# A change to a kernel

A Trainium2 kernel in raw Bass. Each change is traced through the code before it is run; then its result is given, and at the end why.

## The inputs

From the reference program:

~~~python
kernel_name = 'mk_prb_d1_jaxref_r8_880fde'
_drawn_inputs = setup_inputs
def setup_inputs(seed: int=0):
    np.random.seed(seed)
    _w = jnp.asarray
    def _L0_attn_setup():
        import jax, jax.numpy as jnp
        import numpy as np
        N_HEADS = 16
        D_HEAD = 128
        D_MODEL = 256
        MAXLEN = 256
        key = jax.random.key(seed)
        ks = jax.random.split(key, 9)
        b, t = (2, 256)
        hd = N_HEADS * D_HEAD
        init = 0.02
        return {'x': jax.random.normal(ks[0], (b, t, D_MODEL), dtype=jnp.float32), 'Wq': jax.random.normal(ks[1], (D_MODEL, hd), dtype=jnp.float32) * init, 'bq': jnp.zeros((hd,), dtype=jnp.float32), 'Wk': jax.random.normal(ks[2], (D_MODEL, hd), dtype=jnp.float32) * init, 'bk': jnp.zeros((hd,), dtype=jnp.float32), 'Wv': jax.random.normal(ks[3], (D_MODEL, hd), dtype=jnp.float32) * init, 'bv': jnp.zeros((hd,), dtype=jnp.float32), 'Wo': jax.random.normal(ks[4], (hd, D_MODEL), dtype=jnp.float32) * init, 'bo': jnp.zeros((D_MODEL,), dtype=jnp.float32)}
    _L0_attn_in = _L0_attn_setup()
    def _L0_ffn_setup():
        import jax, jax.numpy as jnp
        import numpy as np
        TOPK = 6
        CAP = 128
        ROUTE_SCALE = 1.0
        key = jax.random.key(seed)
        k = jax.random.split(key, 6)
        B, T, C = (2, 256, 256)
        E, H, HS = (64, 32, 64)
        std = 0.01
        return {'x': jax.random.normal(k[0], (B, T, C), jnp.float32), 'w_gate': jax.random.normal(k[1], (C, E), jnp.float32) * std, 'w_shared_up': jax.random.normal(k[2], (C, 2 * HS), jnp.float32) * std, 'w_shared_down': jax.random.normal(k[3], (HS, C), jnp.float32) * std, 'w_up': jax.random.normal(k[4], (E, C, 2 * H), jnp.float32) * std, 'w_down': jax.random.normal(k[5], (E, H, C), jnp.float32) * std}
    _L0_ffn_in = _L0_ffn_setup()
    _d = {'L0_attn_x': _L0_attn_in['x'], 'L0_attn_Wq': _L0_attn_in['Wq'], 'L0_attn_bq': _L0_attn_in['bq'], 'L0_attn_Wk': _L0_attn_in['Wk'], 'L0_attn_bk': _L0_attn_in['bk'], 'L0_attn_Wv': _L0_attn_in['Wv'], 'L0_attn_bv': _L0_attn_in['bv'], 'L0_attn_Wo': _L0_attn_in['Wo'], 'L0_attn_bo': _L0_attn_in['bo'], 'L0_ffn_w_gate': _L0_ffn_in['w_gate'], 'L0_ffn_w_shared_up': _L0_ffn_in['w_shared_up'], 'L0_ffn_w_shared_down': _L0_ffn_in['w_shared_down'], 'L0_ffn_w_up': _L0_ffn_in['w_up'], 'L0_ffn_w_down': _L0_ffn_in['w_down']}
    _x0 = _d['L0_attn_x']
    _d['L0_attn_x'] = jax.random.normal(jax.random.fold_in(jax.random.key(seed), 1), (4, 1024, 256), dtype=_x0.dtype)
    del _x0
    return _d
def setup_inputs(seed=0):
    import zlib
    import numpy as np
    out = dict(_drawn_inputs(seed))
    spreads = {'L0_attn_bq': (0.0, 0.8),
     'L0_attn_bk': (0.0, 0.8),
     'L0_attn_bv': (0.0, 0.1),
     'L0_attn_bo': (0.0, 0.1)}
    factors = {'L0_attn_Wq': 8.0,
     'L0_attn_Wk': 8.0,
     'L0_ffn_w_gate': 8.0,
     'L0_ffn_w_shared_up': 8.0,
     'L0_ffn_w_shared_down': 8.0,
     'L0_ffn_w_up': 8.0,
     'L0_ffn_w_down': 8.0}
    for name, (base, spread) in spreads.items():
        noise = np.random.default_rng([zlib.crc32(name.encode()), seed]).standard_normal(out[name].shape)
        drawn = base * np.exp(spread * noise) if base else spread * noise
        out[name] = jnp.asarray(drawn.astype(out[name].dtype))
    for name, factor in factors.items():
        out[name] = (out[name] * factor).astype(out[name].dtype)
    return out
~~~

## The kernel

This version passes the check below. Parts that the changes do not touch are left out, as marked.

~~~python
from contextlib import ExitStack
import concourse.bass as bass
from concourse import mybir
F32 = mybir.dt.float32
BF16 = mybir.dt.bfloat16
F16 = mybir.dt.float16
RMAX = bass.bass_isa.ReduceOp.max
U32 = mybir.dt.uint32
ALU = mybir.AluOpType
ACT = mybir.ActivationFunctionType
AX = mybir.AxisListType
P = 128
TOPK = 6
# ... lines 14 to 20 left out
def causal_attention_with_moe(nc, x, Wq, bq, Wk, bk, Wv, bv, Wo, bo, w_gate, w_sup, w_sdown, w_up, w_down, out):
    B, T, C = x.shape
# ... lines 23 to 27 left out
    NT = B * T // P
    TB = T // P
    TPH = T // H
    E = w_gate.shape[1]
    HE = w_down.shape[1]
    HS = w_sdown.shape[0]
    G4 = 4
    NG = NT // G4
    EG = 4
    SLOTS = E * CAP
    assert C == 256 and T == 1024 and H == 16 and E == 64 and EG * HE == P and H * D == HD
    xn_d = nc.dram_tensor("xn_rows", (NT * P, C), F32, kind="Internal").ap()
    xnT_d = nc.dram_tensor("xn_columns", (P, 2, KC, NT * P), F16, kind="Internal").ap()
    routed_d = nc.dram_tensor("routed", (P, NT, C), F32, kind="Internal").ap()
# ... lines 42 to 45 left out
    wup_v = w_up.rearrange("(g e) (k p) n -> g p e k n", e=EG, p=P)
    wdn_v = w_down.rearrange("(g e) h c -> g (e h) c", e=EG)
    with ExitStack() as ctx:
        def sb(name, shape, dt=F32):
            return ctx.enter_context(nc.sbuf_tensor(name, shape, dt))
        def sem(name):
            return ctx.enter_context(nc.semaphore(name))
        ctx.enter_context(nc.allow_non_contiguous_dma("small bias columns and weight slices"))
        resid = sb("resid", [P, NT, C])
        cvec = sb("cvec", [P, C])
        ident = sb("ident", [P, P])
# ... lines 57 to 67 left out
        slot_idx = sb("slot_idx", [P, NT, TOPK], U32)
        gate_w = sb("gate_w", [P, NT, TOPK])
        hold_v = sb("hold_v", [P, 3])
        hold_a = sb("hold_a", [P, 3])
        hold_p = sb("hold_p", [P, 2])
        stage_x = sb("stage_x", [P, 2, C])
        stage_i = sb("stage_i", [P, 2, TOPK], U32)
        stage_w = sb("stage_w", [P, 2, TOPK])
        got = sb("got", [P, 2, TOPK, C])
# ... lines 77 to 87 left out
        held = sem("held")
# ... lines 89 to 101 left out
        z_step = sem("z_step")
        top_step = sem("top_step")
        z_read = sem("z_read")
        hs_step = sem("hs_step")
        hs_ready = sem("hs_ready")
        ht_done = sem("ht_done")
        ht_ready = sem("ht_ready")
# ... lines 109 to 114 stand in the diff
        route_ready = sem("route_ready")
        zero_stored = sem("zero_stored")
        xT_in = sem("xT_in")
        q_done = sem("q_done")
        k_done = sem("k_done")
        qf_ready = sem("qf_ready")
        q_ready = sem("q_ready")
# ... lines 122 to 149 left out
        scattered = sem("scattered")
# ... lines 151 to 163 left out
        eo_a = sem("eo_a")
        eo_d = sem("eo_d")
        eo_stored = sem("eo_stored")
# ... lines 167 to 169 left out
        routed_ready = sem("routed_ready")
# ... lines 171 to 174 left out
        def psb(name, shape, dt=F32):
            return pro.enter_context(nc.sbuf_tensor(name, shape, dt))
        stats = psb("stats", [P, NT, 6])
        mean = psb("mean", [P, NT])
        var = psb("var", [P, NT])
        tmp_a = psb("tmp_a", [P, NT])
        tmp_b = psb("tmp_b", [P, NT])
        std = psb("std", [P, NT])
        xn = psb("xn", [P, G4, C])
        xnt = psb("xnt", [P, KC, G4 * P])
        xnth = psb("xnth", [P, 2, KC, G4 * P], F16)
        work = psb("work", [P, 4 * NT * E])
        stg = [work[:, 0:2 * NT * E], work[:, 2 * NT * E:]]
        bvB = psb("bvB", [P, H, P])
        absmax = psb("absmax", [P, 4])
        biasmax = psb("biasmax", [P, 2])
        bound = psb("bound", [P, 4])
        bounds = psb("bounds", [P, 4])
        expo_u = psb("expo_u", [P, 4], U32)
        expo = psb("expo", [P, 4])
        sinv_u = psb("sinv_u", [P, 4], U32)
        scale_u = psb("scale_u", [P, 4], U32)
        w_gs = psb("w_gs", [P, KC, E + 2 * HS])
        w_sd = psb("w_sd", [2 * HS, C])
        z = psb("z", [P, G4, E])
        v8 = psb("v8", [P, G4, 8])
        i8 = psb("i8", [P, G4, 8], U32)
        sg = psb("sg", [P, G4, HS])
        sh = psb("sh", [P, G4, HS])
        hsT = psb("hsT", [2 * HS, 2 * P])
        v8all = psb("v8all", [P, NT, 8])
        i8all = psb("i8all", [P, NT, 8])
        zeros = psb("zeros", [P, 4 * C])
        bvT = psb("bvT", [P, H])
        iota_e = psb("iota_e", [P, E])
        slot0 = psb("slot0", [P, E])
        tri = psb("tri", [P, P], BF16)
# ... lines 212 to 217 stand in the diff
        pro.close()
        xT = sb("xT", [P, 2, KC, T], F16)
        qf = sb("qf", [P, T])
        qT = sb("qT", [P, 2, 2, T], F16)
        kT = sb("kT", [P, 2, 2, T], F16)
        vh = sb("vh", [P, 2, 2, TB * D], F16)
        nmax0 = sb("nmax0", [P, TB])
# ... lines 225 to 234 left out
        ex = sb("ex", [P, 2, EG, C])
        exT = sb("exT", [P, 2, EG, KC, P])
        eup = sb("eup", [P, 2, EG, KC, 2 * HE])
        edn = sb("edn", [P, 2, C])
        eg = sb("eg", [P, 2, EG, HE])
        eh = sb("eh", [P, 2, EG, HE])
        ehT = sb("ehT", [P, 2, P])
        eo = sb("eo", [P, 2, EG, C])
# ... lines 243 to 261 left out
        def _(sp):
            sp.dma_start(resid[:, 0:NT // 2, :], x_v[:, 0:NT // 2, :]).then_inc(x_in, 16)
            sp.dma_start(resid[:, NT // 2:, :], x_v[:, NT // 2:, :]).then_inc(x_in, 16)
            sp.dma_start(w_gs[:, :, 0:E], w_gate.rearrange("(k p) n -> p k n", p=P)).then_inc(w_in, 16)
            sp.dma_start(w_gs[:, :, E:], w_sup.rearrange("(k p) n -> p k n", p=P)).then_inc(w_in, 16)
# ... lines 267 to 274 left out
            with sp.Fori(0, NG) as g:
                sp.wait_ge(xn_ready, G4 * g + G4)
                sp.dma_start(xn_d.rearrange("(t p) c -> p t c", p=P)[:, bass.ds(g * G4, G4), :], xn[:]).then_inc(xn_stored, 16)
                sp.wait_ge(xn_low, KC * g + KC)
                for n in range(2):
                    sp.dma_start(xnT_d[:, n, :, bass.ds(g * (G4 * P), G4 * P)], xnth[:, n, :, :]).then_inc(xt_stored, 16)
# ... lines 281 to 285 left out
            sp.wait_ge(xt_stored, 32 * NG)
# ... lines 287 to 294 left out
            sp.wait_ge(scattered, 16 * TOPK * NT)
            sp.wait_ge(y_added, TB * H + 1)
            rows_v = disp_d.rearrange("(g e p) c -> p g e c", e=EG, p=P)
            up_v = w_up.rearrange("e (k p) n -> p e k n", p=P)
            down_v = w_down.rearrange("(g e) h c -> (e h) g c", e=EG)
            def load_experts(g, first):
                for u in range(2):
                    if not first:
                        sp.wait_ge(et_done, 2 * g + u - 1)
                    sp.dma_start(ex[:, u, :, :], rows_v[:, bass.ds(2 * g + u, 1), :, :].rearrange("p a e c -> p (a e) c")).then_inc(ex_in[u], 16)
                for u in range(2):
                    if not first:
                        sp.wait_ge(eu_done, 2 * g + u - 1)
                    for e in range(EG):
                        sp.dma_start(eup[:, u, e, :, :], up_v[:, bass.ds((2 * g + u) * EG + e, 1), :, :].rearrange("p a k n -> p (a k) n")).then_inc(eup_in[u], 16)
                for u in range(2):
                    if not first:
                        sp.wait_ge(ed_done, 2 * g + u - 1)
                    sp.dma_start(edn[:, u, :], down_v[:, bass.ds(2 * g + u, 1), :].rearrange("p a c -> p (a c)")).then_inc(edn_in[u], 16)
            load_experts(0, True)
            with sp.Fori(1, E // EG // 2) as g:
# ... lines 316 to 319 left out
        def _(pool):
            pool.memset(zeros[:], 0.0).then_inc(const_ready, 1)
            pool.memset(ident[:], 0.0).then_inc(fill_ready, 1)
# ... lines 323 to 326 left out
            pool.iota(iota_e[:], pattern=[[1, E]], base=0, channel_multiplier=0, allow_small_or_imprecise_dtypes=True).then_inc(fill_ready, 1)
            pool.iota(slot0[:], pattern=[[CAP, E]], base=-1, channel_multiplier=0, allow_small_or_imprecise_dtypes=True).then_inc(fill_ready, 1)
            pool.wait_ge(fill_ready, 7)
            pool.affine_select(out=ident[:], in_=ident[:], compare_op=ALU.not_equal, fill=1.0, base=0,
# ... lines 331 to 337 left out
            for r in range(2):
                pool.wait_ge(bounds_ready, r + 1)
                pool.partition_all_reduce(bounds[:, 2 * r:2 * r + 2], bound[:, 2 * r:2 * r + 2], P, RMAX).then_inc(scale_ready, 1)
                for n in range(2):
                    w = (wq, wk, wv, wo)[2 * r + n]
                    pool.wait_ge(whigh, 2 * r + n + 1)
                    pool.tensor_tensor(w[:, 1, :, :].rearrange("p a b -> p (a b)"), stg[n],
                                       w[:, 0, :, :].rearrange("p a b -> p (a b)"), ALU.subtract).then_inc(wsplit, 1)
# ... lines 346 to 358 stand in the diff
                    pool.tensor_copy(stage_i[:, u, :], slot_idx[:, bass.ds(2 * tt + u, 1), :].rearrange("p a k -> p (a k)")).then_inc(stage_idx, 1)
                pool.wait_ge(stage_in, 32 * tt + 32)
                pool.wait_ge(stage_idx, 2 * tt + 2)
                pool.wait_ge(held, 2 * tt + 1)
                pool.tensor_tensor(hold_p[:, 0:1], ident[:, 0:1], ident[:, 1:2], ALU.mult).then_inc(held, 1)
                for u in range(2):
                    for k in range(TOPK):
# ... lines 366 to 380 stand in the diff
                    for k in range(TOPK):
                        pool.indirect_dma_start(
                            out=got[:, u, k, :], out_offset=None, in_=eout_d,
                            in_offset=bass.IndirectOffsetOnAxis(ap=stage_i[:, u, k:k + 1], axis=0),
                            bounds_check=SLOTS + P - 1, oob_is_err=False).then_inc(gathered[u], 16)
                for u in range(2):
                    pool.wait_ge(gathered[u], 16 * TOPK * (tt + 1))
                    step = 2 * TOPK * (2 * tt + u)
                    for k in range(TOPK):
                        pool.tensor_tensor(part[:, k % 2, :], got[:, u, k, :], stage_w[:, u, k:k + 1].to_broadcast([P, C]), ALU.mult).then_inc(mix_step, 1)
                        pool.wait_ge(mix_step, step + 2 * k + 1)
                        src = cvec[:] if k == 0 else mix[:, u, :]
# ... lines 393 to 398 stand in the diff
                if b:
                    pool.wait_ge(fin_ready, b)
                pool.dma_start(rows, routed_d[:, b * TB:(b + 1) * TB, :]).then_inc(routed_in, 16)
                tiles = resid[:, b * TB:(b + 1) * TB, :]
                if b < B - 1:
                    pool.wait_ge(routed_in, 16 * (b + 1))
                    pool.wait_ge(y_added, TB * H * (b + 1) + 1)
                    pool.tensor_tensor(tiles, tiles, rows, ALU.add).then_inc(fin_ready, 1)
# ... lines 407 to 410 left out
        def _(pe):
# ... lines 412 to 416 left out
            NGS = E + 2 * HS
            def transpose_x(g):
                for t in range(G4):
                    pe.wait_ge(xn_ready, G4 * g + t + 1)
                    for k in range(KC):
                        mm = pe.transpose(xt_ps[k][:, t * P:(t + 1) * P], xn[:, t, k * P:(k + 1) * P], ident[:])
                mm.then_inc(xt_done, 1)
            def shared_down(g, first):
                pe.wait_ge(ht_ready, g + 1)
                if not first:
                    pe.wait_ge(d_added, 2 * g)
                for t in range(G4):
# ... lines 429 to 432 left out
            def group(g, before, after):
# ... lines 434 to 436 left out
                for t in range(G4):
# ... lines 438 to 446 left out
                for n in range(2):
                    mm = pe.transpose(ps_t[:, 0, n * P:(n + 1) * P], sh[:, 2 * n:2 * n + 2, :].rearrange("p t h -> p (t h)"), ident[:])
# ... lines 449 to 451 left out
            pe.wait_ge(bias_ready, 1)
            pe.wait_ge(wreload[1], 16)
            for h in range(H):
                mm = pe.matmul(ps_y[:, 0:C], bvB[:, h, :], stg[1][:, h * C:(h + 1) * C], start=(h == 0), stop=(h == H - 1))
            mm.then_inc(cvec_done, 1)
            group(1, 1, True)
            with pe.Fori(2, NG - 1) as g:
# ... lines 459 to 465 stand in the diff
            banks = [ps_s[:, 0, 0:512], ps_s[:, 0, 512:1024], ps_s[:, 1, 0:512], ps_s[:, 1, 512:1024],
                     ps_t[:, 0, :], ps_t[:, 1, :], ps_o[:], ps_y[:]]
            for n in range(4):
                mm = pe.matmul(banks[n], tri[:], flat[:, n * 512:(n + 1) * 512], start=True, stop=True)
            for n in range(4):
                mm = pe.matmul(banks[4 + n], ones[:], flat[:, n * 512:(n + 1) * 512], start=True, stop=True)
            mm.then_inc(count_done, 1)
            PASSES = ((0, 0), (0, 1), (1, 0))
            def project_q(i, s, h):
                for m in range(H):
                    if m % (H // 2) == 0:
                        pe.wait_ge(k_ready, 2 * i + 2 * m // H + 1)
                    for n, (a, c) in enumerate(PASSES):
                        for k in range(KC):
                            mm = pe.matmul(ps_s[:, 1, m * TPH:(m + 1) * TPH], wq[:, a, k, m * D:(m + 1) * D],
                                           xT[:, c, k, bass.ds(h * TPH, TPH)], start=(n + k == 0), stop=(n + k == 3))
                    if m % (H // 2) == H // 2 - 1:
                        mm.then_inc(q_done, 1)
            def project_k(s, h):
                for half in range(T // 512):
                    for n, (a, c) in enumerate(PASSES):
                        for k in range(KC):
                            mm = pe.matmul(ps_s[:, 1, half * 512:(half + 1) * 512], wk[:, a, k, bass.ds(h * D, D)],
                                           xT[:, c, k, half * 512:(half + 1) * 512], start=(n + k == 0), stop=(n + k == 3))
                    mm.then_inc(k_done, 1)
            def project_v(h, half, bank):
                for r in range(4):
                    tok = (4 * half + r) * P
                    for n, (a, c) in enumerate(PASSES):
                        for k in range(KC):
                            mm = pe.matmul(ps_t[:, bank, r * D:(r + 1) * D], xT[:, a, k, tok:tok + P],
                                           wv[:, c, k, bass.ds(h * D, D)], start=(n + k == 0), stop=(n + k == 3))
# ... lines 498 to 507 left out
            def transposes(i, j, project):
                pe.wait_ge(p_ready, TB * i + j + 1)
                for n, (what, jj, c) in enumerate(T_RING):
# ... lines 511 to 513 left out
                    for r in range(4 * c, min(4 * c + 4, j + 1)):
                        mm = pe.transpose(ps_t[:, n % 2, (r - 4 * c) * P:(r - 4 * c + 1) * P],
                                          prob[:, j % 2, r * P:(r + 1) * P], ident[:])
# ... lines 517 to 526 left out
            def project_y(i, h, j):
                pe.wait_ge(o_ready, TB * i + j + 1)
                pe.wait_ge(y_added, TB * i + j + 1)
                for n, (a, c) in enumerate(PASSES):
                    mm = pe.matmul(ps_y[:, 0:C], oT[:, j % 2, a, :], wo[:, c, bass.ds(h, 1), :].rearrange("p a c -> p (a c)"),
# ... lines 532 to 539 left out
            def step(i, u, j, project, ahead, first=False):
                un = 1 - u
                if j < TB - 1:
                    transposes(i, j + 1, project)
                elif ahead:
                    transposes(i + 1, 0, True)
                def next_v(half):
                    pe.wait_ge(t_ready, bank_count(i, V_RING[half]))
                    project_v((i + 1) % H, half, V_RING[half] % 2)
                if project and j == 0:
                    pe.wait_ge(xT_in, 32 * ((i + 1) // H) + 32)
                    pe.wait_ge(p_ready, TB * i + 2)
                    project_k(un, (i + 1) % H)
                if project and j in (1, 2):
                    next_v(j - 1)
                if j < TB - 3:
                    scores_free(i, j + 3, project)
                    scores(u, j + 3)
                elif ahead:
                    if j == TB - 3:
                        pe.wait_ge(q_ready, 2 * i + 4)
                        pe.wait_ge(k_ready, 2 * i + 4)
                    scores_free(i + 1, j + 3 - TB, True)
                    scores(un, j + 3 - TB)
                if project and j == 1:
                    project_q(i + 1, un, (i + 1) % H)
                pv(i, u, j, project)
                if not first:
                    if j:
                        project_y(i, i % H, j - 1)
                    else:
                        project_y(i - 1, (i - 1) % H, TB - 1)
                if j == TB - 1 and not ahead:
                    project_y(i, i % H, j)
            def attention(i0, heads, last):
                def steps(i, u, lo, hi, project=True, ahead=True):
                    for j in range(lo, hi):
                        step(i, u, j, project, ahead)
                step(i0, 0, 0, True, True, first=True)
                with pe.Fori(i0 // 2, (i0 + heads) // 2 - 1) as ip:
# ... lines 580 to 598 left out
            project_v(0, 1, 1)
            project_q(0, 0, 0)
            pe.wait_ge(qf_ready, 2)
            first_scores(0)
            attention(0, H, False)
            ex_ps = [[ps_s[:, u, 0:512], ps_s[:, u, 512:1024]] for u in range(2)]
            h_ps = [ps_o, ps_y]
# ... lines 606 to 617 stand in the diff
                                              ex[:, u, e, k * P:(k + 1) * P], ident[:])
                    mm.then_inc(et_done, 1)
                for u in range(2):
                    n = 2 * g + u
                    pe.wait_ge(eup_in[u], 16 * EG * (g + 1))
                    pe.wait_ge(eta_ready, n + 1)
                    pe.wait_ge(etd_ready, n + 1)
                    for e in range(EG):
# ... lines 626 to 629 left out
                for u in range(2):
                    n = 2 * g + u
                    pe.wait_ge(eh_ready, n + 1)
                    pe.transpose(h_ps[u][:, 0:P], eh[:, u, :, :].rearrange("p e h -> p (e h)"), ident[:]).then_inc(eht_done, 1)
                for u in range(2):
                    n = 2 * g + u
                    pe.wait_ge(edn_in[u], 16 * (g + 1))
                    pe.wait_ge(eht_ready, 2 * g + 2)
                    for e in range(EG):
# ... lines 639 to 644 stand in the diff
            attention(H, (B - 1) * H, True)
        @block.scalar
        def _(act):
            def high_weights(r):
                for n in range(2):
                    w, scale = (wq, wk, wv, wo)[2 * r + n], scales[:, 2 * r + n:2 * r + n + 1]
                    act.wait_ge(wscale_step, 8 * r + 8)
# ... lines 652 to 659 left out
            def group(g, before, after):
# ... lines 661 to 665 left out
                for n in range(2):
                    src = ps_s[:, 1, n * 512:n * 512 + 2 * (E + 2 * HS)].rearrange("p (t n) -> p t n", t=2)[:, :, E + HS:]
# ... lines 668 to 679 left out
            with act.Fori(1, NG - 1) as g:
                group(g, True, True)
            group(NG - 1, True, False)
            act.wait_ge(z_read, 2 * NG)
            nc.scalar.activation(wexp[:], v8all[:, :, 0:TOPK], ACT.Exp, scale=-1.0).then_inc(logit_exp, 1)
# ... lines 685 to 695 left out
            def high_k(i, u, h):
                for half in range(2):
# ... lines 698 to 700 left out
                    nc.scalar.activation(kT[:, u, 0, cols], ps_s[:, 1, cols], ACT.Identity, bias=bkT[:, bass.ds(h, 1)]).then_inc(k_high, 1)
# ... lines 702 to 707 left out
            def step(i, u, j, project, ahead, first=False):
                un = 1 - u
                if j < TB - 1:
                    high_transposed(i, j + 1, project)
                elif ahead:
                    high_transposed(i + 1, 0, True)
                if project and j in (1, 2):
                    high_v(ring_count(i, V_RING[j - 1]), un, j - 1, V_RING[j - 1] % 2)
                if project and j == 0:
                    high_k(i + 1, un, (i + 1) % H)
                if j == 1:
                    softmax_exp(i, 4)
                if 3 <= j < TB - 2:
                    softmax_exp(i, j + 2)
                elif j >= TB - 2 and ahead:
                    softmax_exp(i + 1, j + 2 - TB)
                act.wait_ge(o_done, TB * i + j + 1)
                nc.scalar.activation(oT[:, j % 2, 0, :], ps_o[:, 0:P], ACT.Copy, scale=O_SHIFT)
                nc.scalar.activation(oF[:, j % 2, :], ps_o[:, 0:P], ACT.Copy, scale=O_SHIFT).then_inc(o_high, 1)
                if j == 0:
                    softmax_exp(i, 3)
                if j == TB - 1 and ahead:
                    softmax_exp(i + 1, 2)
                if project and j == 1:
                    high_q(i + 1, un)
            def attention(i0, heads, last):
                def steps(i, u, lo, hi, project=True, ahead=True):
                    for j in range(lo, hi):
                        step(i, u, j, project, ahead)
                step(i0, 0, 0, True, True, first=True)
                with act.Fori(i0 // 2, (i0 + heads) // 2 - 1) as ip:
# ... lines 739 to 745 left out
            nc.scalar.copy(hold_a[:, 0:1], logit_scale[:]).then_inc(o_high, 1)
            high_k(0, 0, 0)
            high_v(1, 0, 0, 0)
            high_v(2, 0, 1, 1)
            high_q(0, 0)
            softmax_exp(0, 0)
            softmax_exp(0, 1)
# ... lines 753 to 759 stand in the diff
                    nc.scalar.copy(exT[:, u, 0:2, :, :].rearrange("p e k s -> p (e k s)"), ps_s[:, u, 0:512]).then_inc(eta_ready, 1)
                for u in range(2):
                    n = 2 * g + u
                    act.wait_ge(eu_done, n + 1)
                    src = ps_t[:, u, 0:EG * 2 * HE].rearrange("p (e n) -> p e n", e=EG)[:, :, 0:HE]
                    nc.scalar.activation(eg[:, u, :, :], src, ACT.Exp, scale=-1.0).then_inc(eg_exp, 1)
                for u in range(2):
                    n = 2 * g + u
                    act.wait_ge(eht_done, n + 1)
                    nc.scalar.copy(ehT[:, u, :], (ps_o, ps_y)[u][:, 0:P]).then_inc(eht_ready, 1)
# ... lines 770 to 776 stand in the diff
                    n = 2 * g + u
                    act.wait_ge(eo_a, n + 1)
# ... lines 779 to 784 stand in the diff
            softmax_exp(H, 2)
            attention(H, (B - 1) * H, True)
        @block.vector
        def _(dve):
            V = nc.vector
            dve.wait_ge(x_in, 32)
            for t in range(NT):
                V.bn_stats(stats[:, t, :], resid[:, t, :]).then_inc(ln_step, 1)
            steps = [NT]
            def ln(ins):
                steps[0] += 1
                ins.then_inc(ln_step, 1)
                dve.wait_ge(ln_step, steps[0])
            dve.wait_ge(ln_step, NT)
            me, se, mo, so = stats[:, :, 1], stats[:, :, 2], stats[:, :, 4], stats[:, :, 5]
            ln(V.tensor_tensor(mean[:], me, mo, ALU.add))
            ln(V.tensor_scalar(mean[:], mean[:], 0.5, None, ALU.mult))
            ln(V.tensor_tensor(tmp_a[:], me, mo, ALU.subtract))
            ln(V.tensor_tensor(tmp_a[:], tmp_a[:], tmp_a[:], ALU.mult))
            ln(V.tensor_tensor(tmp_b[:], se, so, ALU.add))
            ln(V.scalar_tensor_tensor(tmp_b[:], tmp_a[:], C / 4.0, tmp_b[:], ALU.mult, ALU.add))
            V.tensor_scalar(var[:], tmp_b[:], 1.0 / C, EPS, ALU.mult, ALU.add).then_inc(stats_ready, 1)
            dve.wait_ge(std_ready, 1)
            ln(V.reciprocal(tmp_a[:], std[:]))
            ln(V.tensor_tensor(tmp_a[:], tmp_a[:], var[:], ALU.mult))
            ln(V.tensor_tensor(tmp_a[:], tmp_a[:], std[:], ALU.add))
            ln(V.tensor_scalar(tmp_a[:], tmp_a[:], 0.5, None, ALU.mult))
            ln(V.reciprocal(std[:], tmp_a[:]))
            dve.wait_ge(w_in, W_IN)
            V.tensor_copy(bvB[:], bvT[:].unsqueeze(2).to_broadcast([P, H, P])).then_inc(bias_ready, 1)
            wcount = [0]
            def wstep(ins):
                wcount[0] += 1
                ins.then_inc(wscale_step, 1)
                dve.wait_ge(wscale_step, wcount[0])
            def weight_scales(r):
# ... lines 821 to 829 left out
                if r == 0:
                    V.scalar_tensor_tensor(bound[:, two], absmax[:, two], XN_BOUND * XN_BOUND, biasmax[:],
                                           ALU.mult, ALU.add).then_inc(bounds_ready, 1)
                else:
                    wstep(V.tensor_scalar(bound[:, 2:3], absmax[:, 2:3], XN_BOUND * XN_BOUND, None, ALU.mult))
# ... lines 835 to 838 left out
                wstep(V.tensor_scalar(expo[:, two], expo[:, two], -1.0, float(TOP + 126 + 127), ALU.mult, ALU.add))
# ... lines 840 to 842 left out
                wstep(V.tensor_scalar(expo[:, two], expo[:, two], -1.0, 254.0, ALU.mult, ALU.add))
                wstep(V.tensor_copy(sinv_u[:, two], expo[:, two]))
            gs = [ps_s[:, 1, n * 512:n * 512 + 2 * (E + 2 * HS)].rearrange("p (t n) -> p t n", t=2) for n in range(2)]
            def normalise(g, before):
# ... lines 847 to 849 left out
                for t in range(G4):
                    V.tensor_scalar(xn[:, t, :], resid[:, bass.ds(g * G4 + t, 1), :].rearrange("p a c -> p (a c)"),
                                    mean[:, bass.ds(g * G4 + t, 1)], std[:, bass.ds(g * G4 + t, 1)],
                                    ALU.subtract, ALU.mult).then_inc(xn_ready, 1)
            def add_shared(g):
                dve.wait_ge(d_done, g + 1)
                for n, src in enumerate((ps_t[:, 1, :], ps_o[:])):
                    dst = resid[:, bass.ds(g * G4, G4), :].rearrange("p (a t) c -> p t a c", t=2)[:, n, :, :]
                    V.tensor_tensor(dst, src.rearrange("p (a c) -> p a c", a=2), dst, ALU.add).then_inc(d_added, 1)
            def group(g, before, after):
# ... lines 860 to 865 left out
                for n in range(2):
                    V.tensor_scalar(z[:, 2 * n:2 * n + 2, :], gs[n][:, :, 0:E], LOGIT_LOW, LOGIT_HIGH, ALU.max, ALU.min).then_inc(z_step, 1)
                dve.wait_ge(z_step, 2 * g + 2)
                V.memset(hold_v[:, 0:1], 0.0)
                for t in range(G4):
                    V.max(v8[:, t, :], z[:, t, :]).then_inc(top_step, 1)
                dve.wait_ge(g_exp, 2 * g + 2)
                V.tensor_scalar(sg[:], sg[:], 1.0, None, ALU.add).then_inc(hs_step, 1)
# ... lines 874 to 876 left out
                for n in range(2):
                    V.tensor_tensor(sg[:, 2 * n:2 * n + 2, :], gs[n][:, :, E + HS:], sh[:, 2 * n:2 * n + 2, :], ALU.mult).then_inc(hs_step, 1)
                dve.wait_ge(hs_step, 4 * g + 4)
                for n in range(2):
                    ins = V.tensor_tensor(sh[:, 2 * n:2 * n + 2, :], gs[n][:, :, E:E + HS], sg[:, 2 * n:2 * n + 2, :], ALU.mult)
                ins.then_inc(hs_ready, 1)
                dve.wait_ge(top_step, 2 * G4 * g + G4)
                V.memset(hold_v[:, 1:2], 0.0)
                for t in range(G4):
                    V.max_index(i8[:, t, :], v8[:, t, :], z[:, t, :]).then_inc(top_step, 1)
                V.tensor_copy(v8all[:, bass.ds(g * G4, G4), :], v8[:]).then_inc(z_read, 1)
                dve.wait_ge(top_step, 2 * G4 * g + 2 * G4)
                V.tensor_copy(i8all[:, bass.ds(g * G4, G4), :], i8[:]).then_inc(z_read, 1)
# ... lines 890 to 898 left out
            wstep(V.tensor_tensor(logit_scale[:], inv[:, 0:1], inv[:, 1:2], ALU.mult))
            wstep(V.tensor_scalar(logit_scale[:], logit_scale[:], SCALE, None, ALU.mult))
            wstep(V.tensor_tensor(out_scale[:], inv[:, 2:3], inv[:, 3:4], ALU.mult))
            wstep(V.tensor_scalar(out_scale[:], out_scale[:], 1.0 / O_SHIFT, None, ALU.mult))
            wstep(V.tensor_scalar(bqT[:], bqT[:], scales[:, 0:1], None, ALU.mult))
            wstep(V.tensor_scalar(bkT[:], bkT[:], scales[:, 1:2], None, ALU.mult))
            V.memset(hold_v[:, 2:3], 0.0).then_inc(y_added, 1)
            dve.wait_ge(cvec_done, 1)
            V.tensor_tensor(cvec[:], ps_y[:, 0:C], cvec[:], ALU.add).then_inc(cvec_ready, 1)
            with dve.Fori(1, NG - 1) as g:
                group(g, True, True)
            group(NG - 1, True, False)
            add_shared(NG - 1)
            count = [0]
            def step(ins):
                count[0] += 1
                ins.then_inc(route_step, 1)
                dve.wait_ge(route_step, count[0])
            dve.wait_ge(z_read, 2 * NG)
            dve.wait_ge(wsplit, 4)
            dve.wait_ge(const_ready, 5)
# ... lines 920 to 931 stand in the diff
                step(V.tensor_copy(tot_a[:, 8 * n:8 * n + 8, :].rearrange("p t e -> p (t e)"), totals[n]))
            src, dst = tot_a, tot_b
            d = 1
            while d < NT:
                step(V.tensor_copy(dst[:, 0:d, :], src[:, 0:d, :]))
                step(V.tensor_tensor(dst[:, d:, :], src[:, d:, :], src[:, 0:NT - d, :], ALU.add))
                src, dst = dst, src
                d *= 2
            for n in range(4):
                got_n = ps_s[:, n // 2, (n % 2) * 512:(n % 2 + 1) * 512].rearrange("p (t e) -> p t e", t=8)
                lo = 1 if n == 0 else 0
                if n == 0:
                    step(V.tensor_copy(cnt[:, 0:1, :], got_n[:, 0:1, :]))
                step(V.tensor_tensor(cnt[:, 8 * n + lo:8 * n + 8, :], got_n[:, lo:, :], src[:, 8 * n + lo - 1:8 * n + 7, :], ALU.add))
            step(V.tensor_scalar(eq[:], cnt[:], float(CAP), 4.0 * SLOTS, ALU.is_gt, ALU.mult))
            step(V.tensor_tensor(cnt[:], cnt[:], slot0[:].unsqueeze(1).to_broadcast([P, NT, E]), ALU.add))
            step(V.tensor_tensor(cnt[:], cnt[:], eq[:], ALU.add))
            step(V.tensor_scalar(cnt[:], cnt[:], float(SLOTS), None, ALU.min))
            for k in range(TOPK):
                step(V.tensor_tensor(eq[:], iota_b, choice(k), ALU.is_equal))
                step(V.tensor_tensor(eq[:], eq[:], cnt[:], ALU.mult))
                step(V.tensor_reduce(slotf[:, :, k:k + 1], eq[:], AX.X, ALU.add))
            V.tensor_copy(slot_idx[:], slotf[:]).then_inc(route_ready, 1)
            dve.wait_ge(logit_exp, 1)
            step(V.tensor_scalar(wexp[:], wexp[:], 1.0, None, ALU.add))
            step(V.reciprocal(slotf[:], wexp[:]))
            step(V.tensor_reduce(wsum[:], slotf[:], AX.X, ALU.add))
            step(V.reciprocal(wsum[:], wsum[:]))
            V.tensor_tensor(gate_w[:], slotf[:], wsum[:].unsqueeze(2).to_broadcast([P, NT, TOPK]), ALU.mult).then_inc(route_ready, 1)
            def full_q(i):
                for half in range(2):
                    dve.wait_ge(q_done, 2 * i + half + 1)
                    slots = slice(half * (H // 2), (half + 1) * (H // 2))
                    V.tensor_tensor(qf[:].rearrange("p (t m) -> p m t", m=H)[:, slots, :],
                                    ps_s[:, 1, half * 512:(half + 1) * 512].rearrange("p (m t) -> p m t", m=H // 2),
                                    bqT[:, slots].unsqueeze(2).to_broadcast([P, H // 2, TPH]), ALU.add).then_inc(qf_ready, 1)
# ... lines 968 to 971 left out
            def low_k(i, u, h):
                for half in range(2):
                    dve.wait_ge(k_high, 2 * i + half + 1)
                    cols = slice(half * 512, (half + 1) * 512)
                    V.scalar_tensor_tensor(kT[:, u, 1, cols], ps_s[:, 1, cols], bkT[:, bass.ds(h, 1)], kT[:, u, 0, cols],
                                           ALU.add, ALU.subtract).then_inc(k_ready, 1)
# ... lines 978 to 981 left out
            def block_max(i, j):
# ... lines 983 to 985 left out
                V.tensor_tensor(nmax[:, j:j + 1], nmax0[:, j:j + 1], logit_scale[:], ALU.mult).then_inc(max_ready, 1)
# ... lines 987 to 997 left out
            def scale_of_y(i, j):
                dve.wait_ge(r_step, TB * i + j + 1)
                V.tensor_tensor(yscale[:, j:j + 1], rinv[:, j:j + 1], out_scale[:], ALU.mult).then_inc(r_ready, 1)
            def add_y(i, b, j):
                dve.wait_ge(y_done, TB * i + j + 1)
                dve.wait_ge(r_ready, TB * i + j + 1)
                row = resid[:, bass.ds(b * TB + j, 1), :].rearrange("p a c -> p (a c)")
                V.scalar_tensor_tensor(out=row, in0=ps_y[:, 0:C], scalar=yscale[:, j:j + 1], in1=row,
                                       op0=ALU.mult, op1=ALU.add).then_inc(y_added, 1)
            def step(i, u, j, project, ahead, first=False):
                un = 1 - u
                ib, jb = (i, j - 1) if j else (i - 1, TB - 1)
                if not first:
                    invert_sum(ib, jb)
                if j < TB - 1:
                    low_transposed(i, j + 1, project)
                elif ahead:
                    low_transposed(i + 1, 0, True)
                if not first:
                    scale_of_y(ib, jb)
                if project and j == 0:
                    low_k(i + 1, un, (i + 1) % H)
                if project and j in (1, 2):
                    low_v(ring_count(i, V_RING[j - 1]), un, j - 1, V_RING[j - 1] % 2)
                if j < TB - 3:
                    block_max(i, j + 3)
                elif ahead:
                    block_max(i + 1, j + 3 - TB)
                if project and j == 1:
                    full_q(i + 1)
                dve.wait_ge(o_high, TB * i + j + 2)
                V.tensor_tensor(oT[:, j % 2, 1, :], oF[:, j % 2, :], oT[:, j % 2, 0, :], ALU.subtract).then_inc(o_ready, 1)
                if not first:
                    add_y(ib, ib // H, jb)
                if project and j in (2, 3):
                    low_q(i + 1, un, j - 2)
                if j == TB - 1 and not ahead:
                    invert_sum(i, j)
                    scale_of_y(i, j)
                    add_y(i, i // H, j)
            def attention(i0, heads, last):
                def steps(i, u, lo, hi, project=True, ahead=True):
                    for j in range(lo, hi):
                        step(i, u, j, project, ahead)
                step(i0, 0, 0, True, True, first=True)
                with dve.Fori(i0 // 2, (i0 + heads) // 2 - 1) as ip:
# ... lines 1044 to 1050 left out
            low_v(1, 0, 0, 0)
            low_v(2, 0, 1, 1)
            full_q(0)
            low_q(0, 0, 0)
            low_q(0, 0, 1)
            block_max(0, 0)
            block_max(0, 1)
# ... lines 1058 to 1064 stand in the diff
                    V.tensor_copy(exT[:, u, 2:4, :, :].rearrange("p e k s -> p (e k s)"), ps_s[:, u, 512:1024]).then_inc(etd_ready, 1)
                for u in range(2):
                    n = 2 * g + u
                    up = ps_t[:, u, 0:EG * 2 * HE].rearrange("p (e n) -> p e n", e=EG)
                    dve.wait_ge(eg_exp, n + 1)
                    V.tensor_scalar(eg[:, u], eg[:, u], 1.0, None, ALU.add).then_inc(eh_step, 1)
                    dve.wait_ge(eh_step, 3 * n + 1)
                    V.reciprocal(eh[:, u], eg[:, u]).then_inc(eh_step, 1)
                    dve.wait_ge(eh_step, 3 * n + 2)
                    V.tensor_tensor(eg[:, u], up[:, :, 0:HE], eh[:, u], ALU.mult).then_inc(eh_step, 1)
                    dve.wait_ge(eh_step, 3 * n + 3)
                    V.tensor_tensor(eh[:, u], up[:, :, HE:], eg[:, u], ALU.mult).then_inc(eh_ready, 1)
# ... lines 1077 to 1088 stand in the diff
            low_transposed(H, 0, True)
            attention(H, (B - 1) * H, True)
            dve.wait_ge(routed_in, 16 * B)
            dve.wait_ge(y_added, TB * B * H + 1)
            dve.wait_ge(fin_ready, B - 1)
            tiles = resid[:, (B - 1) * TB:, :]
            V.tensor_tensor(tiles, tiles, got[:].rearrange("p u k c -> p (u k) c")[:, 0:TB, :], ALU.add).then_inc(fin_ready, 1)
# ... lines 1096 to 1113 left out
~~~

## The check

Each version is built for the chip and then run in the instruction-level simulator with its race detector on. The run must end, and the outputs must be finite and agree with the reference within bounds. A version can fail by a data race, a semaphore race, a deadlock, NaN or inf, wrong values, a read of memory that it has not written, or a refusal by the build. The simulator fills memory that was never written with NaN and refuses most reads of bytes that still belong to an earlier tile. The race detector takes semaphore waits and drains, with what follows from them, as order. Queue order serves between TensorE's matmuls and transposes, except in the row-tile case below; on another engine it does not order a compute instruction's write after an earlier compute instruction's read, whatever the distance. It also counts as data races, when nothing orders them, two engines on one PSUM bank and 32-partition quadrant, reads included; two matmuls from different row tiles of one tiling mode into one bank and quadrant; and two Pool instructions in which different Q7 cores both read or both write the same 16 partitions, the cores being counted from each operand's start partition. A wait on an engine's compute instruction covers its earlier compute instructions. Most reads of SBUF or PSUM bytes last written under another tensor's name are refused, padding included.

## Change 1, to the kernel above

~~~diff
--- before.py
+++ after.py
@@ -109,6 +109,7 @@
         d_done = sem("d_done")
         d_added = sem("d_added")
         route_step = sem("route_step")
+        mask_step = sem("mask_step")
         mask_ready = sem("mask_ready")
         count_done = sem("count_done")
         logit_exp = sem("logit_exp")
@@ -212,6 +213,7 @@
         ones = psb("ones", [P, P], BF16)
         eq, cnt, tot_a, tot_b = [work[:, n * NT * E:(n + 1) * NT * E].rearrange("p (t e) -> p t e", t=NT) for n in range(4)]
         maskb = psb("maskb", [P, NT, E], BF16)
+        chosen = [work[:, k * G4 * E:(k + 1) * G4 * E].rearrange("p (t e) -> p t e", t=G4) for k in range(TOPK)]
         slotf = psb("slotf", [P, NT, TOPK])
         wexp = psb("wexp", [P, NT, TOPK])
         wsum = psb("wsum", [P, NT])
@@ -346,13 +348,28 @@
                     if r == 0:
                         pool.wait_ge(wsplit, n + 1)
                         pool.dma_start(stg[n].rearrange("p (k n) -> p k n", k=(KC, H)[n]), views[2 + n]).then_inc(wreload[n], 16)
+            with pool.Fori(0, NG) as g:
+                pool.wait_ge(z_read, 2 * g + 2)
+                pool.tensor_tensor(hold_p[:, 1:2], ident[:, 0:1], ident[:, 1:2], ALU.mult)
+                for k in range(TOPK):
+                    pool.tensor_tensor(chosen[k], iota_e[:].unsqueeze(1).to_broadcast([P, G4, E]),
+                                       i8all[:, bass.ds(g * G4, G4), k:k + 1].to_broadcast([P, G4, E]), ALU.is_equal).then_inc(mask_step, 1)
+                pool.wait_ge(mask_step, 10 * g + 6)
+                for k in range(3):
+                    pool.tensor_tensor(chosen[k], chosen[k], chosen[k + 3], ALU.add).then_inc(mask_step, 1)
+                pool.wait_ge(mask_step, 10 * g + 9)
+                pool.tensor_tensor(chosen[0], chosen[0], chosen[1], ALU.add).then_inc(mask_step, 1)
+                pool.wait_ge(mask_step, 10 * g + 10)
+                pool.tensor_tensor(hold_p[:, 0:1], ident[:, 0:1], ident[:, 1:2], ALU.mult)
+                pool.tensor_tensor(maskb[:, bass.ds(g * G4, G4), :], chosen[0], chosen[2], ALU.add).then_inc(mask_ready, 1)
             pool.wait_ge(route_ready, 2)
             pool.wait_ge(xn_stored, 16 * NG)
             pool.wait_ge(zero_stored, 16 * (SLOTS // (4 * P) + 1))
             xn_t = xn_d.rearrange("(t p) c -> p t c", p=P)
-            with pool.Fori(0, NT // 2) as tt:
-                pool.wait_ge(scattered, 16 * TOPK * 2 * tt)
-                pool.wait_ge(held, 2 * tt)
+            def dispatch(tt, first):
+                if not first:
+                    pool.wait_ge(scattered, 16 * TOPK * 2 * tt)
+                    pool.wait_ge(held, 2 * tt)
                 pool.tensor_tensor(hold_p[:, 0:1], ident[:, 0:1], ident[:, 1:2], ALU.mult).then_inc(held, 1)
                 for u in range(2):
                     pool.dma_start(stage_x[:, u, :], xn_t[:, bass.ds(2 * tt + u, 1), :].rearrange("p a c -> p (a c)")).then_inc(stage_in, 16)
@@ -366,15 +383,19 @@
                         pool.indirect_dma_start(
                             out=disp_d, out_offset=bass.IndirectOffsetOnAxis(ap=stage_i[:, u, k:k + 1], axis=0),
                             in_=stage_x[:, u, :], in_offset=None, bounds_check=SLOTS - 1, oob_is_err=False).then_inc(scattered, 16)
+            dispatch(0, True)
+            with pool.Fori(1, NT // 2) as tt:
+                dispatch(tt, False)
             pool.wait_ge(cvec_ready, 1)
             pool.wait_ge(eo_stored, 16 * E // EG)
             per = 2 * TOPK + 1
-            with pool.Fori(0, NT // 2) as tt:
+            def combine(tt, first):
                 for u in range(2):
                     pool.tensor_copy(stage_i[:, u, :], slot_idx[:, bass.ds(2 * tt + u, 1), :].rearrange("p a k -> p (a k)")).then_inc(g_idx, 1)
                     pool.tensor_copy(stage_w[:, u, :], gate_w[:, bass.ds(2 * tt + u, 1), :].rearrange("p a k -> p (a k)")).then_inc(g_idx, 1)
                 pool.wait_ge(g_idx, 4 * tt + 4)
-                pool.wait_ge(routed_ready, 32 * tt)
+                if not first:
+                    pool.wait_ge(routed_ready, 32 * tt)
                 pool.wait_ge(held, NT + tt)
                 pool.tensor_tensor(hold_p[:, 0:1], ident[:, 0:1], ident[:, 1:2], ALU.mult).then_inc(held, 1)
                 for u in range(2):
@@ -393,6 +414,9 @@
                         pool.tensor_tensor(mix[:, u, :], part[:, k % 2, :], src, ALU.add).then_inc(mix_step, 1)
                         pool.wait_ge(mix_step, step + 2 * k + 2)
                     pool.dma_start(routed_d[:, bass.ds(2 * tt + u, 1), :].rearrange("p a c -> p (a c)"), mix[:, u, :]).then_inc(routed_ready, 16)
+            combine(0, True)
+            with pool.Fori(1, NT // 2) as tt:
+                combine(tt, False)
             pool.wait_ge(routed_ready, 16 * NT)
             rows = got[:].rearrange("p u k c -> p (u k) c")[:, 0:TB, :]
             for b in range(B):
@@ -459,7 +483,7 @@
                 group(g, 2, True)
             group(NG - 1, 2, False)
             shared_down(NG - 1, False)
-            pe.wait_ge(mask_ready, 1)
+            pe.wait_ge(mask_ready, NG)
             pe.wait_ge(d_added, 2 * NG)
             pe.wait_ge(cvec_ready, 1)
             flat = maskb[:].rearrange("p t e -> p (t e)")
@@ -606,12 +630,13 @@
             out_ps = [[ps_s[:, 0, 0:C], ps_s[:, 0, 512:512 + C], ps_s[:, 1, 0:C], ps_s[:, 1, 512:512 + C]],
                       [ps_t[:, 0, 0:C], ps_t[:, 1, 0:C], ps_o[:, 0:C], ps_y[:, 0:C]]]
             pe.wait_ge(y_added, TB * H + 1)
-            with pe.Fori(0, E // EG // 2) as g:
+            def experts(g, first):
                 for u in range(2):
                     n = 2 * g + u
                     pe.wait_ge(ex_in[u], 16 * (g + 1))
-                    pe.wait_ge(eo_a, 2 * g)
-                    pe.wait_ge(eo_d, 2 * g)
+                    if not first:
+                        pe.wait_ge(eo_a, 2 * g)
+                        pe.wait_ge(eo_d, 2 * g)
                     for e in range(EG):
                         for k in range(KC):
                             mm = pe.transpose(ex_ps[u][e // 2][:, ((e % 2) * KC + k) * P:((e % 2) * KC + k + 1) * P],
@@ -639,6 +664,9 @@
                         mm = pe.matmul(out_ps[u][e], ehT[e * HE:(e + 1) * HE, u, :],
                                        edn[e * HE:(e + 1) * HE, u, :], start=True, stop=True)
                     mm.then_inc(ed_done, 1)
+            experts(0, True)
+            with pe.Fori(1, E // EG // 2) as g:
+                experts(g, False)
             pe.wait_ge(eo_a, E // EG)
             pe.wait_ge(eo_d, E // EG)
             first_scores(H)
@@ -753,7 +781,7 @@
             high_transposed(0, 0, True)
             softmax_exp(0, 2)
             attention(0, H, False)
-            with act.Fori(0, E // EG // 2) as g:
+            def experts(g, first):
                 for u in range(2):
                     n = 2 * g + u
                     act.wait_ge(et_done, n + 1)
@@ -770,7 +798,8 @@
                 for u in range(2):
                     n = 2 * g + u
                     act.wait_ge(ed_done, n + 1)
-                    act.wait_ge(eo_stored, 32 * g)
+                    if not first:
+                        act.wait_ge(eo_stored, 32 * g)
                     src = ps_t[:, :, 0:C] if u else ps_s[:, 0, :].rearrange("p (e c) -> p e c", e=2)[:, :, 0:C]
                     nc.scalar.copy(eo[:, u, 0:2, :], src).then_inc(eo_a, 1)
                 for u in range(2):
@@ -779,6 +808,9 @@
                     act.wait_ge(eo_d, n + 1)
                     dst = eout_d[0:SLOTS, :].rearrange("(g e p) c -> p g e c", e=EG, p=P)
                     act.dma_start(dst[:, bass.ds(n, 1), :, :].rearrange("p a e c -> p (a e) c"), eo[:, u, :, :]).then_inc(eo_stored, 16)
+            experts(0, True)
+            with act.Fori(1, E // EG // 2) as g:
+                experts(g, False)
             softmax_exp(H, 0)
             softmax_exp(H, 1)
             high_transposed(H, 0, True)
@@ -920,12 +952,6 @@
             iota_b = iota_e[:].unsqueeze(1).to_broadcast([P, NT, E])
             def choice(k):
                 return i8all[:, :, k:k + 1].to_broadcast([P, NT, E])
-            for k in range(TOPK):
-                dst = tot_a if k == 0 else eq
-                step(V.tensor_tensor(dst[:], iota_b, choice(k), ALU.is_equal))
-                if k:
-                    step(V.tensor_tensor(tot_a[:], tot_a[:], eq[:], ALU.add))
-            V.tensor_copy(maskb[:], tot_a[:]).then_inc(mask_ready, 1)
             dve.wait_ge(count_done, 1)
             totals = (ps_t[:, 0, :], ps_t[:, 1, :], ps_o[:], ps_y[:])
             for n in range(4):
@@ -1058,7 +1084,7 @@
             block_max(0, 2)
             low_transposed(0, 0, True)
             attention(0, H, False)
-            with dve.Fori(0, E // EG // 2) as g:
+            def experts(g, first):
                 for u in range(2):
                     n = 2 * g + u
                     dve.wait_ge(et_done, n + 1)
@@ -1077,12 +1103,16 @@
                 for u in range(2):
                     n = 2 * g + u
                     dve.wait_ge(ed_done, n + 1)
-                    dve.wait_ge(eo_stored, 32 * g)
+                    if not first:
+                        dve.wait_ge(eo_stored, 32 * g)
                     if u:
                         V.tensor_copy(eo[:, u, 2, :], ps_o[:, 0:C])
                         V.tensor_copy(eo[:, u, 3, :], ps_y[:, 0:C]).then_inc(eo_d, 1)
                     else:
                         V.tensor_copy(eo[:, u, 2:4, :], ps_s[:, 1, :].rearrange("p (e c) -> p e c", e=2)[:, :, 0:C]).then_inc(eo_d, 1)
+            experts(0, True)
+            with dve.Fori(1, E // EG // 2) as g:
+                experts(g, False)
             block_max(H, 0)
             block_max(H, 1)
             block_max(H, 2)
~~~

### Trace

1. Hunks in order.
 - New semaphore `mask_step`.
 - New views `chosen[k]`, k = 0..5, over `work`, fp32, [P, 4, 64].
 - Pool: new loop over NG groups building `maskb` from `i8all` and `iota_e`, with `mask_step`, `mask_ready` and two `hold_p` columns.
 - Pool `dispatch`: trip 0 peeled; its waits on `scattered` and `held` dropped there.
 - Pool `combine`: trip 0 peeled; its `routed_ready` wait dropped there.
 - PE: `mask_ready` threshold 1 becomes NG.
 - PE, ACT and DVE `experts`: trip 0 peeled; waits on `eo_a`, `eo_d`, `eo_stored` dropped there.
 - DVE: the six compares, the adds and the copy into `maskb` removed.

2. Constants: B = 4, T = 1024, P = 128, so NT = 32 and NG = 8. `work` has 4·32·64 = 8192 fp32 columns. `stg[0]` is columns 0..4095 and `stg[1]` is 4096..8191. `eq` is 0..2047, `cnt` 2048..4095, `tot_a` 4096..6143, `tot_b` the rest. `chosen[k]` is 256k..256k+255, so the six views fill 0..1535, inside `stg[0]` and inside `eq`. All are views of the one tensor `work`, so no other name's bytes are read. No space is added apart from the semaphore.

3. Are the operands legal? Pool compares fp32 `iota_e` with fp32 `i8all` (the psb default) and writes fp32; the last add writes BF16 `maskb` in SBUF. No PSUM operand appears, which the Trainium skill forbids to GpSimd. All operands start at partition 0, so core k works on its own 16 partitions in each instruction. `iota_e` is filled before `pool.wait_ge(fill_ready, 7)`. Closed.

4. Values. For a group, six one-hot planes are made, then c0+=c3, c1+=c4, c2+=c5, then c0+=c1, then `maskb` = c0+c2. This is the sum of all six, 0 or 1, as the removed code made it. Indices `g * G4`, G4 cover tiles 0..3 at g = 0, 12..15 at g = 3, 28..31 at g = 7. Closed.

5. Counts. Each trip increments `mask_step` 6 + 3 + 1 = 10 times. At g = 0 the waits are 6, 9, 10; at g = 3 they are 36, 39, 40; at g = 7 they are 76, 79, 80. All match. `mask_ready` rises once a trip to 8, the value in `pe.wait_ge(mask_ready, NG)`. Closed.

6. Is `i8all` ready when read? Pool waits `z_read` ≥ 2g+2. DVE increments twice a group, the second time on `V.tensor_copy(i8all[...], i8[:])`. Value 2g+2 is therefore that copy's completion, and Pool's wait covers the write. DVE does not rewrite that slice. Closed.

7. Can the new place of the loop deadlock? Pool enters it after the two weight rounds and needs only `z_read`. The DVE groups that feed it have no printed wait on `mask_ready` or `mask_step`; `mask_step` is new, and `mask_ready` was raised before only after all groups, so a group could not have waited on it. DVE's own `wait_ge(wsplit, 4)` is met by Pool work ahead of the loop. PE then gets 8 and raises `count_done`. No cycle.

8. Inside one trip, is each read ordered after its write? The three adds follow wait 10g+6, c0+=c1 follows 10g+9, and the final add follows 10g+10, which covers c2 as well because a wait covers earlier instructions. The in-place adds touch disjoint views. Closed.

9. What orders trip g+1's writes of `chosen` after trip g's reads? The last instruction of trip g is `pool.tensor_tensor(maskb[...], chosen[0], chosen[2], ALU.add).then_inc(mask_ready, 1)`. It reads columns 0..255 and 512..767. Trip g+1 runs `pool.wait_ge(z_read, 2 * g + 2)` for its own g, then `hold_p[:, 1:2]`, then the compares into `chosen[0]`, `chosen[1]`, `chosen[2]`.
 - Numbers: trip 0 ends with its `mask_step` at 10, awaited before the `maskb` add is issued, so that wait says nothing of the add. Trip 1 waits `z_read` ≥ 4 and writes `chosen[0]`. Its next `mask_step` wait is 16, placed after the six writes.
 - Could `z_read` 4 imply `mask_ready` 1? It comes from DVE group 1. By step 7 no group waits on `mask_ready`, and the only printed waiter is PE, for 8, after all groups. So no.
 - Could the `hold_p` instruction serve? It has no increment and nothing waits on it; it is distance only. The check states that outside TensorE queue order does not order a write after an earlier read, whatever the distance. The Trainium skill's GPSIMD page also says that a semaphore gates only what waits on it and does not hold back the next Pool instruction.
 The pair (read of `chosen[0]` by trip g's `maskb` add, write by trip g+1's first compare) is unordered. The same holds for `chosen[2]`. It occurs at seven trip boundaries.

10. Before trip 0, `chosen` lies in `stg[0]`. Pool's subtract at r = 1, n = 0 reads `stg[0]` and raises `wsplit` to 3. Pool waits on `wsplit` only at r = 0 (values 1 and 2). After it come `whigh` 4, the n = 1 subtract and `z_read` 2. The printed wait for `wsplit` 4 is DVE's, after all groups. Whether a left-out line of ACT or DVE makes `z_read` 2 follow `wsplit` 3 is not printed; otherwise this is a second race of the same kind.

11. `hold_p`: column 1 written in trip g is followed by the 10g+6 wait, which covers it before trip g+1. Column 0 of trip g is followed by the wait 10(g+1)+6 on later Pool instructions before its next write. After trip 7, `route_ready` 2 follows `count_done`, which follows `mask_ready` 8 on a later instruction, so `dispatch` is ordered. Closed.

12. Later users of `work`. DVE's `tot_a` copies follow `wsplit` 4 and `count_done`; `eq` follows too, hence after every `maskb` add. `cvec_done` covers PE's read of `stg[1]`. The removed block's `iota_b` and `choice` remain for the slot loop. Closed.

13. Peeled loops. The waits dropped on trip 0 had thresholds 0: 16·6·2·0, 2·0, 32·0, 2·0. They could not hold anything. Increments are unchanged, so `held` is 2·16 = NT after dispatch, which matches `held, NT + tt`. The Fori loops start at 1 with the same bounds, so all trips are kept. Closed.

14. Weighing. The values, counts and peeling hold, and no hang appears. The fault is the missing wait on the `maskb` add before `chosen[0]` is rewritten, present on every schedule at g = 1. The possible `stg[0]` overlap of step 10 would be met earlier and is of the same class. The forecast is a data race on `work` between Pool instructions.

Verdict before the run: it fails with a data race (chance of passing: 9 in 100).

### Result

The version was refused by the build.

~~~text
AssertionError: tensor_tensor on nc.gpsimd: is_equal with in0 dt.float32, in1 dt.float32 and out dt.float32 has no Pool-engine datapath: with a floating-point out the Pool engine runs only pow, or add, subtract and mult on floating-point inputs (neuron-cc: NCC_IBIR766 "the Pool engine only supports pow/add/subtract/mult for float TensorTensor", or NCC_IXCG966 / NCC_IXCG083 when in0 is a 32- or 64-bit integer); use nc.vector.tensor_tensor
  line 1141, in kernel: causal_attention_with_moe(nc, *args)
  line 321, in causal_attention_with_moe: @block.gpsimd
  line 355, in _: pool.tensor_tensor(chosen[k], iota_e[:].unsqueeze(1).to_broadcast([P, G4, E]),
~~~

## Trying a fix

The build refuses the six compares that the change moved to Pool: `pool.tensor_tensor(chosen[k], ..., ALU.is_equal)` has in0 `iota_e`, in1 `i8all` and out `chosen[k]`, all float32, and Pool has no tensor-tensor datapath for `is_equal` into floats. Step 3 checked dtypes and memories but not the operation. The repair must supply the comparison in another form while leaving it on Pool. Each token tile t and choice k has one index per partition, so `tensor_scalar` can compare `iota_e` with that [P, 1] column, four instructions for each k; only the fourth need raise `mask_step`, keeping 10 a trip. The other Pool tensor-tensor operations here are add, subtract and mult. The refusal came before any run, so the orders missing in steps 9 and 10 are supplied too: `wsplit` 4 before the loop, and `mask_ready` g + 1 at each trip's end.

~~~diff
--- before.py
+++ after.py
@@ -349,10 +349,14 @@
                         pool.wait_ge(wsplit, n + 1)
                         pool.dma_start(stg[n].rearrange("p (k n) -> p k n", k=(KC, H)[n]), views[2 + n]).then_inc(wreload[n], 16)
+            pool.wait_ge(wsplit, 4)
             with pool.Fori(0, NG) as g:
                 pool.wait_ge(z_read, 2 * g + 2)
                 pool.tensor_tensor(hold_p[:, 1:2], ident[:, 0:1], ident[:, 1:2], ALU.mult)
                 for k in range(TOPK):
-                    pool.tensor_tensor(chosen[k], iota_e[:].unsqueeze(1).to_broadcast([P, G4, E]),
-                                       i8all[:, bass.ds(g * G4, G4), k:k + 1].to_broadcast([P, G4, E]), ALU.is_equal).then_inc(mask_step, 1)
+                    for t in range(G4):
+                        ins = pool.tensor_scalar(chosen[k][:, t, :], iota_e[:],
+                                                 i8all[:, bass.ds(g * G4 + t, 1), k:k + 1].rearrange("p a c -> p (a c)"),
+                                                 None, ALU.is_equal)
+                    ins.then_inc(mask_step, 1)
                 pool.wait_ge(mask_step, 10 * g + 6)
                 for k in range(3):
@@ -363,4 +367,5 @@
                 pool.tensor_tensor(hold_p[:, 0:1], ident[:, 0:1], ident[:, 1:2], ALU.mult)
                 pool.tensor_tensor(maskb[:, bass.ds(g * G4, G4), :], chosen[0], chosen[2], ALU.add).then_inc(mask_ready, 1)
+                pool.wait_ge(mask_ready, g + 1)
             pool.wait_ge(route_ready, 2)
             pool.wait_ge(xn_stored, 16 * NG)
~~~

The message names only the tensor-tensor form, so the scalar form should build, with fp32 operands and the same one-hot values. Counts stay 6, 9 and 10 a trip, and both added waits are met by Pool instructions already issued, so no cycle arises. No space is added. The main risk is that Pool also refuses `is_equal` in `tensor_scalar`; smaller ones are a race through left-out lines and the earlier place of the mask loop. Passing is likelier than not. Chance of passing: 72 in 100.

The patched version passed the check.

The run confirms that Pool's `tensor_scalar` takes `is_equal` on these fp32 operands and that the patched version passes the check; it was not run on a chip. The patch cures the refusal and keeps the mask on Pool. It gives up one instruction per choice for four, and the overlap of a trip's last add with the next trip's start. Neither added wait was tested alone, so the need for each is not proven by a run. The try calls the order of step 10 missing, but step 10 left that open: whether `z_read` 2 already follows `wsplit` 3 rests on lines that are left out.

## Why change 1 failed

The deciding rule comes from the message, not from a skill page: it limits Pool's `tensor_tensor` with a floating-point output, and not the comparison itself, as the passing `tensor_scalar` shows. Before the change, the compares were on the Vector engine through `V.tensor_tensor`, which kept them outside that rule. The build stops at the first one traced, so semaphore values and orders play no part.

On a chip. The build refuses this version, so no program exists and nothing reaches a chip.

The trace in hindsight. Step 3 went wrong. It asked "Are the operands legal?" and answered with dtype, memory and start partition: "No PSUM operand appears". It named the operation, "Pool compares fp32", yet assumed without checking that Pool's `tensor_tensor` has `is_equal` for fp32. The removed code did the same compare through `V.tensor_tensor`, and the other printed Pool `tensor_tensor` lines use subtract, mult and add only. That contrast called for a check of the operation on the new engine.

Step 9's race between the `maskb` add of one trip and the next trip's write of `chosen[0]` follows from the printed waits and the check's rule, but it was not run, because the build refused first. Step 10 left its possible overlap with `stg[0]` open, and that was not run either. The patched version keeps the Pool loop and orders both pairs with its added waits, so its pass does not show whether either race would have been reported. Step 14 ranked a later fault first.

To carry over. When a change moves an elementwise instruction from the Vector engine to Pool, check the instruction form and the ALU operation together with the input and output dtypes: by this message, Pool's `tensor_tensor` with a floating-point output has no `is_equal`, while the passing run shows that its `tensor_scalar` has one for fp32.
